# A change to a kernel

A Trainium2 kernel in raw Bass. Each change is traced through the code before it is run; then its result is given, and at the end why.

## The inputs

From the reference program:

~~~python
kernel_name = 'mk_adj_resnorm_d1_adj_r2_fb9445'
_drawn_inputs = setup_inputs
def setup_inputs(seed: int=0):
    np.random.seed(seed)
    _w = jnp.asarray
    def _rec_inputs():
        import jax
        import jax.numpy as jnp
        _gk = jax.random.key(seed)
        x = -9.806e-05 + 1 * jax.random.normal(jax.random.fold_in(_gk, 1), (4096, 64), jnp.float32)
        _w = (1.0 + jnp.arange(4096, dtype=jnp.float32)) ** (-0.5)
        _w = _w / _w.mean()
        _pij = jnp.clip(0.000488281 * _w[:, None] * _w[None, :], 0.0, 1.0)
        _a = jax.random.uniform(jax.random.fold_in(_gk, 2), (4096, 4096)) < _pij
        adj = _a.astype(jnp.int32)
        return (x, adj)
    x, adj = _rec_inputs()
    def _L0_gnn_setup():
        import jax, jax.numpy as jnp
        import numpy as np
        ALPHA = 0.2
        NEG_BIG = -9000000000000000.0
        key = jax.random.key(seed)
        k1, k2, k3, k4, k5 = jax.random.split(key, 5)
        N, M, F_in, F_out = (4096, 4096, 64, 64)
        item_embs = jax.random.normal(k1, (N, F_in), dtype=jnp.float32)
        entity_embs = jax.random.normal(k2, (M, F_in), dtype=jnp.float32)
        adj = jax.random.randint(k3, (N, M), 0, 2, dtype=jnp.int32)
        W = jax.random.normal(k4, (F_in, F_out), dtype=jnp.float32)
        a = jax.random.normal(k5, (2 * F_out, 1), dtype=jnp.float32)
        return {'item_embs': item_embs, 'entity_embs': entity_embs, 'adj': adj, 'W': W, 'a': a}
    _L0_gnn_all = _L0_gnn_setup()
    _L0_gnn_in = {k: v for k, v in _L0_gnn_all.items() if k in ('entity_embs', 'W', 'a')}
    del _L0_gnn_all
    return {'x': x, 'adj': adj, 'L0_gnn_entity_embs': _L0_gnn_in['entity_embs'], 'L0_gnn_W': _L0_gnn_in['W'], 'L0_gnn_a': _L0_gnn_in['a']}
def setup_inputs(seed=0):
    import zlib
    import numpy as np
    out = dict(_drawn_inputs(seed))
    spreads = {}
    factors = {}
    for name, (base, spread) in spreads.items():
        noise = np.random.default_rng([zlib.crc32(name.encode()), seed]).standard_normal(out[name].shape)
        drawn = base * np.exp(spread * noise) if base else spread * noise
        out[name] = jnp.asarray(drawn.astype(out[name].dtype))
    for name, factor in factors.items():
        out[name] = (out[name] * factor).astype(out[name].dtype)
    return out
~~~

## The kernel

This version passes the check below. Parts that the changes do not touch are left out, as marked.

~~~python
import numpy as np
import concourse.bass as bass
from concourse import mybir
from contextlib import ExitStack
P = 128
N, M, F = 4096, 4096, 64
SIZES = (4, 8, 8, 8, 4)
T = max(SIZES)
NG = len(SIZES)
TILE0 = [sum(SIZES[:g]) for g in range(NG)]
NT = N // P
NB = M // P
STEPS = NG * NB
PAIRS = STEPS // 2
GROUP_PAIRS = NB // 2
CHUNK = 4
CHUNKS = STEPS // CHUNK
LATE = NB // CHUNK - 1
RAWS = 8
RING = 44
SLOTS = 5
XS = 4
LAG = 3
TURNED = 4
CODES = 32
SPAN = 128.0
FLOOR = 100.0
LN2 = 0.6931471805599453
Q = 32
QUADS = P // Q
ALPHA = 0.2
CLEAR = 120.0
LEVELS = 84
ONE = 48
EPS = 1e-5
HIST_LAG = 3
HIST_END = 22
ACC_AT = 2
TURN_SUMS_AT = 5
TURN_BACK_AT = 10
ELU_AT = 14
SQUARE_AT = 21
HIST_COPY_AT = 23
SPREAD_AT = 24
DECODE_AT = 27
ROW_AT = 27
DROW_AT = 28
FEATURES_AT = 11
NONE_AT = (27, 29)
RESCALE_AT = 30
NONE = 40
FINISH_AT = {7: 0, 13: 1, 17: 2, 18: 3, 19: 4, 20: 5, 24: 6, 25: 7}
ROWS = N // 512
CODES_AT = 7
PART_AT = (8, 12)
ROWS_EARLY = (0, 1)
def attention_layernorm(nc, x, adj, ent_blocks, turned_in, weights_in, out):
    fp32, bf16, i32 = mybir.dt.float32, mybir.dt.bfloat16, mybir.dt.int32
    fp8, u8, u16, i16 = mybir.dt.float8e3, mybir.dt.uint8, mybir.dt.uint16, mybir.dt.int16
    ALU, ACT, AX = mybir.AluOpType, mybir.ActivationFunctionType, mybir.AxisListType
    def rows(a, g):
        part = a[P * TILE0[g]:P * (TILE0[g] + SIZES[g]), :]
        return part.rearrange("(p t) m -> p t m", p=P)
    ctx = ExitStack()
    with ctx:
        def sb(name, shape, dt):
            return ctx.enter_context(nc.sbuf_tensor(name, shape, dt))
        def ps(name, shape, dt):
            return ctx.enter_context(nc.psum_tensor(name, shape, dt))
        def sem(name):
            return ctx.enter_context(nc.semaphore(name))
# ... lines 72 to 85 left out
        identf = sb("identf", [P, P], fp32)
        stack = sb("stack", [P, 2, CODES], fp32)
        steps_k = sb("steps_k", [P, CODES], fp32)
        steps_key = sb("steps_key", [P, CODES], fp32)
# ... lines 90 to 124 left out
        p_scale = sb("p_scale", [P, 1], fp32)
# ... lines 126 to 132 left out
        share = sb("share", [P, Q], fp32)
# ... lines 134 to 145 left out
        acc = [ps(f"acc{i}", [P, 512], fp32) for i in range(2)]
# ... lines 147 to 160 left out
        stack_done = sem("stack_done")
# ... lines 162 to 178 left out
        p_mm = sem("p_mm")
        p_rows = sem("p_rows")
# ... lines 181 to 185 left out
        shift_step = sem("shift_step")
        bias_done = sem("bias_done")
# ... lines 188 to 217 left out
        last_done = sem("last_done")
        block = ctx.enter_context(nc.Block())
        def cols(g):
            return P * SIZES[g]
        def half(g):
            return SIZES[g] // 2
        def fourth(g):
            return -(-SIZES[g] // QUADS)
        def fourths(g):
            return [(k, t, min(fourth(g), SIZES[g] - t)) for k, t in enumerate(range(0, SIZES[g], fourth(g)))]
        def features_at(g, t):
            at = P * (t % half(g)) + F * (t // half(g))
            return slice(at, at + F)
        def none_half(g):
            return e[:, :, :].rearrange("p t f -> p (t f)")[:, 0:P * half(g)]
        def made_by(s):
            if s < 0:
                return GROUP_PAIRS
            first = NB - (RING - NB)
            return min(PAIRS, (s + RING) // 4 * 2 if s >= first else (GROUP_PAIRS + GROUP_PAIRS * s // first) // 2 * 2)
        def slot(j):
            return j % (RING // 2)
        def mask_made(engine, j):
            engine.wait_ge(mask_done, j + 1)
        def half_of(pair_tile, dtype, k, at, n):
            return pair_tile[:, at:at + n].bitcast(dtype).rearrange("p (n h) -> p n h", h=2)[:, :, k]
        @block.sync
        def _(sp):
            sp.dma_start(w_sb[:, :], weights_in).then_inc(w_in, 16)
            sp.dma_start(ent_nat[:, :, :], ent_blocks).then_inc(nat_in, 16)
            for g in range(NG):
                sp.dma_start(x_sb[:, TILE0[g]:TILE0[g] + SIZES[g], :], rows(x, g)).then_inc(x_in, 16)
            for g in range(NG):
                if g < NG - 1:
                    sp.wait_ge(y_done, g + 1)
                else:
                    sp.wait_ge(last_done, 1)
                sp.dma_start(rows(out, g), y[:, 0:SIZES[g], :]).then_inc(out_done, 16)
            sp.wait_ge(out_done, 16 * NG)
        @block.gpsimd
        def _(pool):
            def load(n):
                g, c = divmod(n, NB // CHUNK)
                if n >= RAWS:
                    pool.wait_ge(pair_mm, (n - RAWS + 1) * CHUNK // 2)
                first = CHUNK // 2 if n == LATE else CHUNK
                pool.dma_start(raw[:, n % RAWS, 0:SIZES[g], 0:P * first],
                               rows(adj, g)[:, :, P * CHUNK * c:P * (CHUNK * c + first)]).then_inc(adj_in[n % RAWS], 16)
                if n == LATE:
                    pool.dma_start(raw[:, n % RAWS, 0:SIZES[g], P * first:P * CHUNK],
                                   rows(adj, g)[:, :, P * (CHUNK * c + first):P * CHUNK * (c + 1)]).then_inc(late_in, 16)
            def deviation(g):
                n = SIZES[g]
                pool.wait_ge(var_done, g + 1)
                pool.tensor_tensor(rstd[:, 0:n], var[:, 0:n], mhalf[:, 0:n], ALU.pow).then_inc(rstd_done, 1)
# ... lines 273 to 275 left out
            pool.memset(ident[:, :], 0.0).then_inc(ident_done, 1)
            pool.memset(identf[:, :], 0.0).then_inc(ident_done, 1)
            pool.wait_ge(ident_done, 2)
            pool.affine_select(out=identf[:, :], in_=identf[:, :], compare_op=ALU.not_equal, fill=1.0,
# ... lines 280 to 289 left out
                    deviations += 1
            for g in range(deviations, NG):
                deviation(g)
        @block.scalar
        def _(act):
            act.wait_ge(const_done, 2)
            act.activation(rstd[:, :], mhalf[:, :], ACT.Exp)
            def place_entities(n):
                h, r = n % 2, NB // 4 * (n // 2)
                act.wait_ge(ent_mm, n + 1)
                dst = ent_sb[:, :, :].rearrange("p (r h) f -> p h r f", h=2)
                act.activation(dst[:, h, r:r + NB // 4, :], ordered[n][:, :].rearrange("p (r f) -> p r f", f=F),
                               ACT.Copy).then_inc(ent_placed, 1)
            def p_row(c):
                act.wait_ge(p_mm, c + 1)
                if c == 0:
                    act.wait_ge(bias_done, 3)
                act.activation(pb[:, 512 * c:512 * c + 512], acc[c % 2][:, :], ACT.Copy, scale=p_scale[:, :]).then_inc(p_rows, 1)
            def store_pair(j):
                i = 2 * j
                act.wait_ge(pair_mm, j + 1)
                if i >= RING:
                    act.wait_ge(x_done, (i - RING) // 2 + 1)
                n = cols(i // NB)
                act.copy(mask[:, slot(j), 0:n].bitcast(i32), pairs[j % TURNED][:, 0:n].bitcast(i32)).then_inc(mask_done, 1)
            def copy_hist(g):
                n = P * half(g)
                act.wait_ge(hist_mm, GROUP_PAIRS * (g + 1))
                if g >= 2:
                    act.wait_ge(turn_back_mm, g - 1)
                act.activation(hist_sb[:, 0:n], hist[:, 0:n], ACT.Copy).then_inc(hist_copied, 1)
            def weights(g, b):
                i = NB * g + b
                part = wts[:, i % SLOTS, 0:cols(g)]
                act.wait_ge(z_done, i + 1)
                act.activation(part, part, ACT.Exp, bias=q_bias[:, b:b + 1], scale=unit[:, :]).then_inc(w_done, 1)
            def elu(g):
                n = SIZES[g]
                act.wait_ge(att_done, g + 1)
                act.activation(e[:, 0:n, :], y[:, 0:n, :], ACT.Exp).then_inc(elu_done, 1)
            def features(g):
                act.wait_ge(turn_back_mm, g + 1)
                act.wait_ge(sums_taken, g + 1)
                if g:
                    act.wait_ge(out_done, 16 * g)
                for t in range(SIZES[g]):
                    ins = act.activation(y[:, t, :], misc[:, features_at(g, t)], ACT.Copy, scale=total[:, t:t + 1])
                ins.then_inc(feats_taken, 1)
            def rescale(g):
                act.wait_ge(rstd_done, g + 1)
                for t in range(SIZES[g]):
                    ins = act.activation(y[:, t, :], y[:, t, :], ACT.Copy, scale=rstd[:, t:t + 1])
                ins.then_inc(y_done, 1)
            def none_rows(g, k):
                n = P * half(g)
                if k:
                    act.wait_ge(none_mm, 2 * g + 1)
                elif g:
                    act.wait_ge(var_done, g)
                act.activation(none_half(g), drow[:, g % 2, n * k:n * k + n], ACT.Relu, scale=2.0 ** (1 - NONE),
                               bias=minus_one[:, :]).then_inc(none_done, 1)
            def squares(g):
                n = SIZES[g]
                act.wait_ge(centred, g + 1)
                act.activation(e[:, 0:n, :], y[:, 0:n, :], ACT.Square).then_inc(square_done, 1)
            def take_row(g):
                act.wait_ge(row_mm, g + 1)
                if g >= 2:
                    act.wait_ge(x_done, GROUP_PAIRS * (g - 1))
                act.activation(drow[:, g % 2, 0:cols(g)], row_ps[:, 0:cols(g)], ACT.Copy).then_inc(drow_done, 1)
            def take_acc(g):
                act.wait_ge(w_used, NB * (g + 1))
                if g:
                    act.wait_ge(turn_back_mm, g)
                act.wait_ge(spread_mm, min(g + 2, NG))
                rows_of_sums = Q * len(fourths(g))
                features_taken = act.activation(acc_sb[:, 0:P * half(g)], acc[0][:, 0:P * half(g)], ACT.Copy)
                if g + 1 < NG:
                    act.activation(wsum_sb[0:rows_of_sums, 0:P * fourth(g)], acc[1][0:rows_of_sums, 0:P * fourth(g)],
                                   ACT.Copy).then_inc(acc_free, 1)
                else:
                    features_taken.then_inc(acc_free, 1)
            for n in range(4):
                place_entities(n)
            for j in range(GROUP_PAIRS):
                store_pair(j)
                if j == CODES_AT:
                    act.wait_ge(offs_done, 2)
                    act.activation(codes[:, :, :], offs, ACT.Exp, bias=code_bias[:, :], scale=SPAN * LN2).then_inc(codes_done, 1)
            copy_hist(0)
            for c in range(len(ROWS_EARLY), ROWS):
                p_row(c)
            act.wait_ge(bias_done, 3)
            for g in range(NG):
                for b in range(NB):
                    s = NB * g + b
                    if g and b == ACC_AT:
                        take_acc(g - 1)
                    if g + 1 < NG and b == DROW_AT:
                        take_row(g + 1)
                    for j in range(made_by(s - 1), made_by(s)):
                        store_pair(j)
                    if g and b == FEATURES_AT:
                        features(g - 1)
                    if g and b == RESCALE_AT:
                        rescale(g - 1)
                    if b in NONE_AT:
                        none_rows(g, NONE_AT.index(b))
                    if g and b == ELU_AT:
                        elu(g - 1)
                    if g and b == SQUARE_AT:
                        squares(g - 1)
                    if g + 1 < NG and b == HIST_COPY_AT:
                        copy_hist(g + 1)
                    weights(g, b)
            take_acc(NG - 1)
            features(NG - 1)
            elu(NG - 1)
        @block.vector
        def _(dve):
            dve.memset(onesf[:, :], 1.0).then_inc(const_done, 1)
            dve.memset(mhalf[:, :], -0.5).then_inc(const_done, 1)
            dve.memset(code_bias[:, :], -FLOOR * LN2).then_inc(const_done, 1)
            dve.memset(minus_one[:, :], -1.0).then_inc(const_done, 1)
            dve.memset(share[:, :], M / P).then_inc(const_done, 1)
            dve.wait_ge(const_done, 1)
            dve.wait_ge(w_in, 16)
            dve.tensor_tensor(a_rep[:, :, :], onesf[0:F, :].unsqueeze(1).to_broadcast([F, 2, P]),
                              w_sb[:, 2 * F:2 * F + 2].unsqueeze(2).to_broadcast([F, 2, P]), ALU.mult).then_inc(rep_done, 1)
            dve.wait_ge(wa_mm, 1)
            dve.tensor_copy(wa_row[:, :, :], acc[0][:, 0:2 * F].rearrange("p (k f) -> p k f", f=F)).then_inc(wa_done, 1)
            dve.wait_ge(wa_done, 1)
            def q_columns():
                dve.wait_ge(nat_in, 16)
                dve.tensor_tensor(ent_wa2[:, :, :], ent_nat[:, :, :], wa_row[:, 1, :].unsqueeze(1).to_broadcast([P, NB, F]),
                                  ALU.mult).then_inc(qcol_step, 1)
                dve.wait_ge(qcol_step, 1)
                dve.tensor_reduce(q_nat[:, :], ent_wa2[:, :, :], AX.X, ALU.add).then_inc(qcol_step, 1)
                dve.wait_ge(qcol_step, 2)
                dve.tensor_reduce(qm[:, 0:1], q_nat[:, :], AX.X, ALU.max).then_inc(qm_done, 1)
                dve.tensor_scalar(qneg[:, :], q_nat[:, :], -1.0, None, ALU.mult).then_inc(qcol_step, 1)
                dve.wait_ge(qcol_step, 3)
                dve.tensor_reduce(qm[:, 1:2], qneg[:, :], AX.X, ALU.max).then_inc(qm_done, 1)
            def q_scale():
                dve.wait_ge(qm_mm, 1)
                dve.tensor_reduce(q_two[:, :], misc[0:2, 0:P], AX.X, ALU.max).then_inc(q_two_done, 1)
                dve.wait_ge(q_two_done, 1)
                dve.wait_ge(ident_done, 3)
                dve.tensor_scalar(q_diag[:, :], identf[0:2, 0:2], q_two[:, :], None, ALU.mult).then_inc(q_diag_done, 1)
                dve.wait_ge(q_order_mm, 1)
                dve.tensor_copy(qcol[:, :].rearrange("p (r h) -> p h r", h=2),
                                acc[1][:, 0:NB].rearrange("p (h r) -> p h r", h=2)).then_inc(q_ordered, 1)
                dve.wait_ge(qg_mm, 1)
                dve.tensor_copy(qg[:, :], misc[:, P:P + 2]).then_inc(qg_done, 1)
                dve.wait_ge(qg_done, 1)
                dve.tensor_tensor(qabs[:, :], qg[:, 0:1], qg[:, 1:2], ALU.max)
                dve.tensor_tensor(qrange[:, :], qg[:, 0:1], qg[:, 1:2], ALU.add).then_inc(q_step, 1)
                dve.wait_ge(q_step, 1)
                dve.tensor_scalar(margin[:, :], qrange[:, :], 0.01, 1e-6, ALU.mult, ALU.add).then_inc(q_step, 1)
                dve.wait_ge(q_step, 2)
                dve.scalar_tensor_tensor(margin[:, :], qabs[:, :], 1e-4, margin[:, :], ALU.mult, ALU.add).then_inc(q_step, 1)
                dve.wait_ge(q_step, 3)
                dve.tensor_tensor(qmin_neg[:, :], qg[:, 1:2], margin[:, :], ALU.add)
                dve.scalar_tensor_tensor(qrange[:, :], margin[:, :], 2.0, qrange[:, :], ALU.mult, ALU.add).then_inc(q_step, 1)
                dve.wait_ge(q_step, 4)
                dve.tensor_scalar(qstep[:, :], qrange[:, :], 1.0 / (CODES * SPAN), None, ALU.mult)
                dve.tensor_scalar(qrange[:, :], qrange[:, :], 1.0 / CODES, None, ALU.mult).then_inc(q_step, 1)
                dve.wait_ge(q_step, 5)
                dve.reciprocal(qinv[:, :], qrange[:, :])
                dve.scalar_tensor_tensor(qbase[:, :], qstep[:, :], FLOOR - 127.0, qmin_neg[:, :], ALU.mult,
                                         ALU.subtract).then_inc(q_step, 1)
                dve.wait_ge(q_step, 6)
                dve.wait_ge(q_ordered, 1)
                dve.tensor_scalar(key_slope[:, 0:1], qstep[:, :], -1.0, None, ALU.mult)
                dve.tensor_scalar(key_slope[:, 1:2], qstep[:, :], -ALPHA, None, ALU.mult)
                dve.tensor_scalar(place[:, :], qcol[:, :], qmin_neg[:, :], qinv[:, :], ALU.add, ALU.mult).then_inc(q_step, 1)
                dve.wait_ge(q_step, 7)
                dve.wait_ge(iota_done, 1)
                dve.tensor_tensor(offs, place[:, :].unsqueeze(2).to_broadcast([P, NB, CODES]),
                                  steps_k[:, :].unsqueeze(1).to_broadcast([P, NB, CODES]), ALU.subtract).then_inc(offs_done, 1)
                dve.wait_ge(offs_done, 1)
                dve.tensor_scalar(offs, offs, 1.0, None, ALU.min).then_inc(offs_done, 1)
                dve.tensor_scalar(steps_key[:, :], steps_k[:, :], SPAN, None, ALU.mult)
                for c in range(2):
                    dve.tensor_tensor(stack[:, c, :], identf[:, 2 * Q * c:2 * Q * c + Q], identf[:, 2 * Q * c + Q:2 * Q * c + 2 * Q],
                                      ALU.add).then_inc(stack_done, 1)
            def p_columns():
                dve.wait_ge(x_in, 16 * NG)
                dve.tensor_tensor(x_wa1[:, :, :], x_sb[:, :, :], wa_row[:, 0, :].unsqueeze(1).to_broadcast([P, NT, F]),
                                  ALU.mult).then_inc(pcol_step, 1)
                dve.wait_ge(pcol_step, 1)
                dve.tensor_reduce(pcol[:, :], x_wa1[:, :, :], AX.X, ALU.add).then_inc(pcol_step, 1)
                dve.wait_ge(pcol_step, 2)
                dve.tensor_reduce(p_top[:, :], pcol[:, :], AX.X, ALU.max).then_inc(p_top_done, 1)
            def p_highest():
                dve.wait_ge(p_top_mm, 1)
                dve.tensor_reduce(p_all[0:1, :], misc[0:1, 320:320 + P], AX.X, ALU.max).then_inc(p_all_done, 1)
            def find_shift():
                dve.wait_ge(p_all_mm, 1)
                dve.tensor_scalar(reach[:, :], misc[:, 448:449], qg[:, 0:1], 0.0, ALU.add, ALU.max).then_inc(shift_step, 1)
                dve.tensor_scalar(shift[:, :], qg[:, 0:1], ALPHA, CLEAR, ALU.mult, ALU.add).then_inc(shift_step, 1)
                dve.wait_ge(shift_step, 2)
                dve.scalar_tensor_tensor(shift[:, :], reach[:, :], 1 - ALPHA, shift[:, :], ALU.mult, ALU.add).then_inc(shift_step, 1)
                dve.wait_ge(shift_step, 3)
                dve.tensor_scalar(q_bias[:, :], qcol[:, :], shift[:, :], None, ALU.subtract).then_inc(bias_done, 1)
                dve.tensor_tensor(base_diff[:, :], shift[:, :], qbase[:, :], ALU.subtract).then_inc(shift_step, 1)
                dve.scalar_tensor_tensor(key_base[:, :], qbase[:, :], -ALPHA, shift[:, :], ALU.mult, ALU.add).then_inc(shift_step, 1)
                dve.scalar_tensor_tensor(span[:, :], qmin_neg[:, :], ALPHA, shift[:, :], ALU.mult, ALU.add).then_inc(shift_step, 1)
                dve.wait_ge(shift_step, 5)
                dve.tensor_scalar(p_base[:, :], pcol[:, :], ALPHA - 1, base_diff[:, :], ALU.mult, ALU.add).then_inc(shift_step, 1)
                dve.wait_ge(shift_step, 7)
                dve.reciprocal(span_inv[:, :], span[:, :]).then_inc(shift_step, 1)
                dve.tensor_scalar(unit[:, :], span[:, :], 1.0 / (3 * LEVELS), None, ALU.mult).then_inc(bias_done, 1)
                dve.wait_ge(shift_step, 8)
                dve.tensor_scalar(p_scale[:, :], span_inv[:, :], (1 - ALPHA) * 3 * LEVELS, None, ALU.mult).then_inc(bias_done, 1)
                dve.tensor_scalar(q_scaled[:, :], span_inv[:, :], (ALPHA - 1) * 3 * LEVELS, None, ALU.mult).then_inc(shift_step, 1)
                dve.tensor_scalar(level_of[:, :], span_inv[:, :], float(LEVELS), None, ALU.mult).then_inc(shift_step, 1)
                dve.wait_ge(shift_step, 9)
                dve.tensor_scalar(q_bend[:, :], qcol[:, :], q_scaled[:, :], None, ALU.mult).then_inc(shift_step, 1)
            def decode(g):
                m = SIZES[g]
                s = slice(TILE0[g], TILE0[g] + m)
                n = 8 * g
                found = misc[:, 0:CODES * m].rearrange("p (t k) -> p t k", k=CODES)
                key_of = lambda a: a[:, 0:m, :]
                dve.wait_ge(spread_mm, g + 1)
                dve.scalar_tensor_tensor(key_of(above), found, 0.0, steps_key[:, :].unsqueeze(1).to_broadcast([P, m, CODES]),
                                         ALU.is_gt, ALU.mult).then_inc(st_step, 1)
                dve.wait_ge(st_step, n + 1)
                dve.scalar_tensor_tensor(key_of(above), found.bitcast(i32), 2.0 ** -23, key_of(above), ALU.mult,
                                         ALU.add).then_inc(st_step, 1)
                dve.wait_ge(st_step, n + 2)
                dve.tensor_reduce(st[:, 3, 0:m].rearrange("p (c r) -> p r c", c=2),
                                  key_of(above).rearrange("p (r c) k -> p r c k", c=2), AX.X, ALU.max).then_inc(st_step, 1)
                dve.wait_ge(st_step, n + 3)
                if g == 0:
                    dve.wait_ge(shift_step, 11)
                dve.scalar_tensor_tensor(st[:, 0, 0:m], st[:, 3, 0:m], key_slope[:, 0:1], p_base[:, s], ALU.mult,
                                         ALU.add).then_inc(st_step, 1)
                dve.tensor_scalar(st[:, 1, 0:m], st[:, 3, 0:m], key_slope[:, 1:2], key_base[:, :], ALU.mult,
                                  ALU.add).then_inc(st_step, 1)
                dve.tensor_scalar(empty[:, s], st[:, 3, 0:m], 1.0, 2.0 ** NONE, ALU.is_le, ALU.mult).then_inc(st_step, 1)
                dve.wait_ge(st_step, n + 6)
                dve.tensor_tensor(st[:, 2, 0:m], st[:, 0, 0:m], st[:, 1, 0:m], ALU.min).then_inc(st_step, 1)
                dve.wait_ge(st_step, n + 7)
                dve.tensor_scalar(level[:, 0:m], st[:, 2, 0:m], level_of[:, :], LEVELS + 1.0, ALU.mult, ALU.min).then_inc(st_step, 1)
                dve.wait_ge(st_step, n + 8)
                if g:
                    dve.wait_ge(row_mm, g)
                dve.scalar_tensor_tensor(dcol[:, 0:m], level[:, 0:m], 3.0 / ONE, empty[:, s], ALU.mult,
                                         ALU.max).then_inc(d_done, 1)
            def take_row(g):
                dve.wait_ge(row_mm, g + 1)
                dve.tensor_copy(drow[:, g % 2, 0:cols(g)], row_ps[:, 0:cols(g)]).then_inc(drow_done, 1)
            def masked(j):
                i = 2 * j
                g, n = i // NB, cols(i // NB)
                mask_made(dve, j)
                dve.wait_ge(drow_done, g + 1)
                if i >= XS:
                    dve.wait_ge(z_done, i - XS + 2)
                dve.tensor_tensor(xm[:, j % (XS // 2), 0:n], mask[:, slot(j), 0:n], drow[:, g % 2, 0:n], ALU.mult).then_inc(x_done, 1)
            def exponents(g, b):
                i, n = NB * g + b, cols(g)
                if i >= SLOTS:
                    dve.wait_ge(w_used, i - SLOTS + 1)
                dve.wait_ge(x_done, i // 2 + 1)
                dve.scalar_tensor_tensor(wts[:, i % SLOTS, 0:n], pb[:, P * TILE0[g]:P * TILE0[g] + n], q_bend[:, b:b + 1],
                                         half_of(xm[:, i // 2 % (XS // 2), :], u8, b % 2, 0, n), ALU.max, ALU.add).then_inc(z_done, 1)
            fin = [0]
            def fin_wait():
                dve.wait_ge(fin_step, fin[0])
            def fin_inc(ins):
                fin[0] += 1
                ins.then_inc(fin_step, 1)
            def totals(g, sums):
                k, c, n = len(fourths(g)), fourth(g), SIZES[g]
                order = lambda a: a.rearrange("p (k c) -> p k c", c=c)
                dve.wait_ge(turn_sums_mm, g + 1)
                dve.reciprocal(order(total[:, 0:n]), sums[:, 0:QUADS * c].rearrange("p (c k) -> p k c", k=QUADS)[:, 0:k, :]
                               ).then_inc(sums_taken, 1)
            def finish(g, part):
                n = SIZES[g]
                y_g, e_g, x_gr = y[:, 0:n, :], e[:, 0:n, :], x_sb[:, TILE0[g]:TILE0[g] + n, :]
                spread = lambda a: a[:, 0:n].unsqueeze(2).to_broadcast([P, n, F])
                if part == 0:
                    totals(g, misc if g + 1 < NG else hist)
                elif part == 1:
                    dve.wait_ge(feats_taken, g + 1)
                    dve.tensor_tensor(y_g, y_g, x_gr, ALU.add).then_inc(att_done, 1)
                elif part == 2:
                    dve.wait_ge(att_done, g + 1)
                    dve.wait_ge(elu_done, g + 1)
                    fin_inc(dve.scalar_tensor_tensor(y_g, y_g, 0.0, x_gr, ALU.max, ALU.add))
                elif part == 3:
                    fin_wait()
                    fin_inc(dve.scalar_tensor_tensor(y_g, e_g, 1.0, y_g, ALU.min, ALU.add))
                elif part == 4:
                    fin_wait()
                    fin_inc(dve.tensor_reduce(mean[:, 0:n], y_g, AX.X, ALU.add))
                elif part == 5:
                    fin_wait()
                    dve.scalar_tensor_tensor(y_g, spread(mean), -1.0 / F, y_g, ALU.mult, ALU.add).then_inc(centred, 1)
                elif part == 6:
                    dve.wait_ge(square_done, g + 1)
                    fin_inc(dve.tensor_reduce(var[:, 0:n], e_g, AX.X, ALU.add))
                elif part == 7:
                    fin_wait()
                    dve.tensor_scalar(var[:, 0:n], var[:, 0:n], 1.0 / F, EPS, ALU.mult, ALU.add).then_inc(var_done, 1)
                else:
                    dve.wait_ge(centred, g + 1)
                    dve.wait_ge(rstd_done, g + 1)
                    dve.tensor_tensor(y_g, y_g, spread(rstd), ALU.mult).then_inc(last_done, 1)
            def finish_last():
# ... lines 604 to 606 left out
                pos = wts[:, 0, 0:n * F].rearrange("p (t f) -> p t f", f=F)
                dve.wait_ge(w_used, STEPS)
                dve.wait_ge(turn_sums_mm, g)
                dve.tensor_copy(wsum_sb[0:sums, 0:P * fourth(g)], acc[1][0:sums, 0:P * fourth(g)]).then_inc(last_wsum, 1)
                for part in (0, 1):
                    finish(g, part)
# ... lines 613 to 621 left out
                for part in (6, 7, 8):
                    finish(g, part)
            def p_row(c):
                dve.wait_ge(p_mm, c + 1)
                if c == ROWS_EARLY[0]:
                    dve.wait_ge(bias_done, 3)
                dve.tensor_scalar(pb[:, 512 * c:512 * c + 512], acc[c % 2][:, :], p_scale[:, :], None,
                                  ALU.mult).then_inc(p_rows_early, 1)
            def entity_part(k):
                f = slice(0, Q) if k == 0 else slice(Q, F)
                dve.tensor_reduce(ent_part[:, f], ent_nat[:, :, f].rearrange("p b f -> p f b"), AX.X, ALU.add).then_inc(part_done, 1)
            q_columns()
            q_scale()
            p_columns()
            p_highest()
            find_shift()
            for c in ROWS_EARLY:
                p_row(c)
            decode(0)
            take_row(0)
            masked(0)
            dve.wait_ge(p_rows, 1)
            for g in range(NG):
                for b in range(NB):
                    s = NB * g + b
                    if g and b in FINISH_AT:
                        finish(g - 1, FINISH_AT[b])
                    if g + 1 < NG and b == DECODE_AT:
                        decode(g + 1)
                    exponents(g, b)
                    if g == 0 and b in PART_AT:
                        entity_part(PART_AT.index(b))
                    if s == 2:
                        dve.wait_ge(p_rows, ROWS - len(ROWS_EARLY))
                    if b % 2 == 0 and s + 2 < STEPS:
                        masked(s // 2 + 1)
            finish_last()
        @block.tensor
        def _(pe):
            pe.wait_ge(w_in, 16)
            pe.wait_ge(rep_done, 1)
            for k in range(2):
                ins = pe.matmul(acc[0][:, F * k:F * k + F], a_rep[:, k, :], w_sb[:, 0:F], start=True, stop=True)
            ins.then_inc(wa_mm, 1)
            def order_entities(n):
                h, r = n % 2, NB // 4 * (n // 2)
                if n == 0:
                    pe.wait_ge(nat_in, 16)
                    pe.wait_ge(ident_done, 3)
                if n == 2:
                    pe.wait_ge(wa_done, 1)
                src = ent_nat[:, :, :].rearrange("p (r c) f -> p c r f", c=2)
                for c in range(2):
                    ins = pe.matmul(ordered[n][c * P // 2:(c + 1) * P // 2, :], identf[:, h::2], src[:, c, r:r + NB // 4, :],
                                    start=True, stop=True)
                ins.then_inc(ent_mm, 1)
            def q_highest():
                pe.wait_ge(qm_done, 2)
                pe.wait_ge(ent_placed, 4)
                pe.matmul(misc[0:2, 0:P], qm[:, :], identf[:, :], start=True, stop=True).then_inc(qm_mm, 1)
            def q_order():
                for h in range(2):
                    for c in range(2):
                        ins = pe.matmul(acc[1][c * P // 2:(c + 1) * P // 2, 16 * h:16 * h + 16], identf[:, h::2],
                                        q_nat[:, c::2], start=True, stop=True)
                ins.then_inc(q_order_mm, 1)
            def q_to_all():
                pe.wait_ge(q_diag_done, 1)
                pe.matmul(misc[:, P:P + 2], onesf[0:2, :], q_diag[:, :], start=True, stop=True).then_inc(qg_mm, 1)
            def p_row(c):
                pe.wait_ge(pcol_step, 2)
                if c - 2 in ROWS_EARLY:
                    pe.wait_ge(p_rows_early, c - 1)
                elif c >= 2:
                    pe.wait_ge(p_rows, c - 1 - len(ROWS_EARLY))
                for t in range(4):
                    ins = pe.transpose(acc[c % 2][:, P * t:P * t + P], pcol[:, 4 * c + t:4 * c + t + 1].to_broadcast([P, P]), identf[:, :])
                ins.then_inc(p_mm, 1)
            def p_highest():
                pe.wait_ge(p_top_done, 1)
                pe.matmul(misc[0:1, 320:320 + P], p_top[:, :], identf[:, :], start=True, stop=True).then_inc(p_top_mm, 1)
            def p_to_all():
                pe.wait_ge(p_all_done, 1)
                pe.matmul(misc[:, 448:449], onesf[0:1, :], p_all[0:1, :], start=True, stop=True).then_inc(p_all_mm, 1)
            def turn_pair(j):
                n = 2 * j // CHUNK
                pe.wait_ge(adj_in[n % RAWS], 16 * (n // RAWS + 1))
                if j == GROUP_PAIRS - 1:
                    pe.wait_ge(late_in, 16)
                if j >= TURNED:
                    mask_made(pe, j - TURNED)
                i = 2 * j
                at = P * (i % CHUNK)
                for t in range(SIZES[i // NB]):
                    ins = pe.transpose(pairs[j % TURNED][:, P * t:P * t + P], raw[:, n % RAWS, t, at:at + 2 * P].bitcast(bf16), ident[:, :])
                ins.then_inc(pair_mm, 1)
            def add_hist(j):
                g, pair = divmod(j, GROUP_PAIRS)
# ... lines 720 to 725 left out
                for k in range(2):
                    i = 2 * j + k
                    for c in range(2):
                        to = Q * (2 * c + k)
                        ins = pe.matmul(hist[to:to + Q, 0:n], codes[:, i % NB, :], half_of(mask[:, slot(j), :], fp8, k, n * c, n),
                                        start=(pair == 0), stop=(pair == GROUP_PAIRS - 1))
                ins.then_inc(hist_mm, 1)
            def spread_hist(g):
                pe.wait_ge(hist_copied, g + 1)
                pe.wait_ge(stack_done, 2)
                if g == 0:
                    pe.wait_ge(shift_step, 3)
                if g >= 2:
                    pe.wait_ge(feats_taken, g - 1)
                for r in range(half(g)):
                    ins = pe.matmul(misc[:, 2 * CODES * r:2 * CODES * r + 2 * CODES], hist_sb[:, P * r:P * r + P],
                                    stack[:, :, :].rearrange("p c k -> p (c k)"), start=True, stop=True)
                ins.then_inc(spread_mm, 1)
            def make_row(g):
                pe.wait_ge(d_done, g + 1)
                for t in range(SIZES[g]):
                    ins = pe.transpose(row_ps[:, P * t:P * t + P], dcol[:, t:t + 1].to_broadcast([P, P]), ident[:, :])
                ins.then_inc(row_mm, 1)
            def weigh(g, b):
                i = NB * g + b
                pe.wait_ge(w_done, i + 1)
                if i == 0:
                    pe.wait_ge(p_rows, ROWS - len(ROWS_EARLY))
                    pe.wait_ge(ent_placed, 4)
                if b == 0 and g:
                    pe.wait_ge(acc_free, g)
                part = wts[:, i % SLOTS, :]
                n = P * half(g)
                for k in range(2):
                    for f in range(2):
                        to = F * k + Q * f
                        pe.matmul(acc[0][to:to + Q, 0:n], ent_sb[:, b, Q * f:Q * f + Q], part[:, n * k:n * k + n],
                                  start=(b == 0), stop=(b == NB - 1))
                for k, t, m in fourths(g):
                    ins = pe.matmul(acc[1][Q * k:Q * k + Q, 0:P * m], onesf[:, 0:Q], part[:, P * t:P * t + P * m],
                                    start=(b == 0), stop=(b == NB - 1))
                ins.then_inc(w_used, 1)
            def add_none(g, k):
                n = P * half(g)
                pe.wait_ge(none_done, 2 * g + k + 1)
                if g == 0:
                    pe.wait_ge(part_done, 2)
                for f in range(2):
                    to = F * k + Q * f
                    pe.matmul(acc[0][to:to + Q, 0:n], ent_part[:, Q * f:Q * f + Q], none_half(g), start=False, stop=False)
                for q, t, m in fourths(g):
                    if t // half(g) == k:
                        at = P * (t - half(g) * k)
                        ins = pe.matmul(acc[1][Q * q:Q * q + Q, 0:P * m], share[:, :], none_half(g)[:, at:at + P * m],
                                        start=False, stop=False)
                ins.then_inc(none_mm, 1)
            def turn_sums(g):
                k = len(fourths(g))
                if g + 1 < NG:
                    pe.wait_ge(acc_free, g + 1)
                    pe.wait_ge(drow_done, g + 2)
                    to = misc
                else:
                    pe.wait_ge(last_wsum, 1)
                    pe.wait_ge(hist_copied, NG)
                    to = hist
                for c in range(fourth(g)):
                    ins = pe.matmul(to[:, QUADS * c:QUADS * c + k], wsum_sb[0:Q * k, P * c:P * c + P],
                                    identf[0:Q * k, 0:Q * k:Q], start=True, stop=True)
                ins.then_inc(turn_sums_mm, 1)
            def turn_back(g):
                if g + 1 < NG:
                    pe.wait_ge(sums_taken, g + 1)
                else:
                    pe.wait_ge(acc_free, NG)
                    pe.wait_ge(drow_done, NG)
                for t in range(half(g)):
                    ins = pe.transpose(misc[:, P * t:P * t + P], acc_sb[:, P * t:P * t + P], identf[:, :])
                ins.then_inc(turn_back_mm, 1)
            hists = [0]
            def hist_to(pair):
                while hists[0] < pair:
                    add_hist(hists[0])
                    hists[0] += 1
            for n in range(4):
                order_entities(n)
            pe.wait_ge(ident_done, 4)
            for j in range(GROUP_PAIRS):
                turn_pair(j)
                if j == 1:
                    q_highest()
                    q_order()
                    q_to_all()
                if j == 11:
                    p_highest()
                    p_to_all()
                if j == 13:
                    for c in ROWS_EARLY:
                        p_row(c)
                hist_to(min(j - 1, 3 * (j - 9)))
            hist_to(GROUP_PAIRS)
            p_row(2)
            p_row(3)
            spread_hist(0)
            p_row(4)
            p_row(5)
            make_row(0)
            for c in range(6, ROWS):
                p_row(c)
            for g in range(NG):
                for b in range(NB):
                    s = NB * g + b
                    if g and b == LAG - 1:
                        weigh(g - 1, NB - 1)
                    for j in range(made_by(s - 1), made_by(s)):
                        turn_pair(j)
                    hist_to(min(made_by(s), GROUP_PAIRS * (g + 2)) if b == HIST_END else made_by(s - HIST_LAG))
                    if g and b == TURN_SUMS_AT:
                        turn_sums(g - 1)
                    if g and b == TURN_BACK_AT:
                        turn_back(g - 1)
                    if s >= LAG and not (g and b == LAG - 1):
                        weigh(*divmod(s - LAG, NB))
                    if b - 1 in NONE_AT:
                        add_none(g, NONE_AT.index(b - 1))
                    if g + 1 < NG and b == SPREAD_AT:
                        spread_hist(g + 1)
                    if g + 1 < NG and b == ROW_AT:
                        make_row(g + 1)
            for i in range(STEPS - LAG, STEPS):
                weigh(*divmod(i, NB))
            turn_sums(NG - 1)
            turn_back(NG - 1)
def kernel(x, adj, L0_gnn_entity_embs, L0_gnn_W, L0_gnn_a):
    import concourse.bacc as bacc
    from concourse.bass_utils import run_bass_kernel_spmd
    x, adj, ent = np.asarray(x), np.asarray(adj), np.asarray(L0_gnn_entity_embs)
    w, a = np.asarray(L0_gnn_W), np.asarray(L0_gnn_a)
    parts = [x[P * a:P * (a + n)].reshape(P, n, F).transpose(2, 1, 0).reshape(F, P * n) for a, n in zip(TILE0, SIZES)]
    xT = np.concatenate(parts, axis=1)
    ent_blocks = ent.reshape(NB, P, F).transpose(1, 0, 2)
    turned_in = np.concatenate([ent.T, xT], axis=0)
    weights_in = np.concatenate([w.T, w.T, a.reshape(2, F).T], axis=1)
# ... lines 869 to 871 left out
    args = {k: nc.dram_tensor(f"{k}_dram", v.shape, mybir.dt.from_np(v.dtype), kind="ExternalInput").ap()
            for k, v in arrays.items()}
    out = nc.dram_tensor("out_dram", (N, F), mybir.dt.float32, kind="ExternalOutput").ap()
# ... lines 875 to 878 left out
~~~

## The check

Each version is built for the chip and then run in the instruction-level simulator with its race detector on. The run must end, and the outputs must be finite and agree with the reference within bounds. A version can fail by a data race, a semaphore race, a deadlock, NaN or inf, wrong values, a read of memory that it has not written, or a refusal by the build. The simulator fills memory that was never written with NaN and refuses most reads of bytes that still belong to an earlier tile. The race detector takes semaphore waits and drains, with what follows from them, as order. Queue order serves between TensorE's matmuls and transposes, except in the row-tile case below; on another engine it does not order a compute instruction's write after an earlier compute instruction's read, whatever the distance. It also counts as data races, when nothing orders them, two engines on one PSUM bank and 32-partition quadrant, reads included; two matmuls from different row tiles of one tiling mode into one bank and quadrant; and two Pool instructions in which different Q7 cores both read or both write the same 16 partitions, the cores being counted from each operand's start partition. A wait on an engine's compute instruction covers its earlier compute instructions. Most reads of SBUF or PSUM bytes last written under another tensor's name are refused, padding included.

## Change 1, to the kernel above

~~~diff
--- before.py
+++ after.py
@@ -2,9 +2,10 @@
 import concourse.bass as bass
 from concourse import mybir
 from contextlib import ExitStack
+import itertools
 P = 128
 N, M, F = 4096, 4096, 64
-SIZES = (4, 8, 8, 8, 4)
+SIZES = (2, 6, 8, 8, 8)
 T = max(SIZES)
 NG = len(SIZES)
 TILE0 = [sum(SIZES[:g]) for g in range(NG)]
@@ -51,9 +52,16 @@
 NONE = 40
 FINISH_AT = {7: 0, 13: 1, 17: 2, 18: 3, 19: 4, 20: 5, 24: 6, 25: 7}
 ROWS = N // 512
-CODES_AT = 7
+CODES_AT = 11
+HIST_FROM = 11
 PART_AT = (8, 12)
-ROWS_EARLY = (0, 1)
+ROWS_EARLY = (0,)
+LATER = (3, 0, 0, 0, 0)
+PACE = {2: 0.72, 4: 1.03, 6: 1.42, 8: 1.8}
+FIRST_STEP = 31.0
+FIRST_LOAD = 11.5
+LOAD_TILE = 0.3125
+DECODING = 5.0
 def attention_layernorm(nc, x, adj, ent_blocks, turned_in, weights_in, out):
     fp32, bf16, i32 = mybir.dt.float32, mybir.dt.bfloat16, mybir.dt.int32
     fp8, u8, u16, i16 = mybir.dt.float8e3, mybir.dt.uint8, mybir.dt.uint16, mybir.dt.int16
@@ -230,11 +238,24 @@
             return slice(at, at + F)
         def none_half(g):
             return e[:, :, :].rearrange("p t f -> p (t f)")[:, 0:P * half(g)]
+        def planned():
+            landed = list(itertools.accumulate((LOAD_TILE * SIZES[j // GROUP_PAIRS] for j in range(PAIRS)), initial=FIRST_LOAD))[1:]
+            made, now = [], FIRST_STEP
+            for s in range(STEPS):
+                g, b = divmod(s, NB)
+                if b == 0 and g:
+                    now = max(now, landed[GROUP_PAIRS * (g + 1) - 1] + DECODING)
+                now += PACE[SIZES[g]]
+                room = min(PAIRS, (s + RING) // 4 * 2)
+                here = sum(t <= now for t in landed) // 2 * 2
+                n = max(GROUP_PAIRS, made[-1] if made else 0, min(room, here))
+                if b >= HIST_END + LATER[g]:
+                    n = max(n, min(PAIRS, GROUP_PAIRS * (g + 2)))
+                made.append(n)
+            return made
+        plan = planned()
         def made_by(s):
-            if s < 0:
-                return GROUP_PAIRS
-            first = NB - (RING - NB)
-            return min(PAIRS, (s + RING) // 4 * 2 if s >= first else (GROUP_PAIRS + GROUP_PAIRS * s // first) // 2 * 2)
+            return plan[s] if s >= 0 else GROUP_PAIRS
         def slot(j):
             return j % (RING // 2)
         def mask_made(engine, j):
@@ -385,7 +406,7 @@
                     s = NB * g + b
                     if g and b == ACC_AT:
                         take_acc(g - 1)
-                    if g + 1 < NG and b == DROW_AT:
+                    if g + 1 < NG and b == DROW_AT + LATER[g]:
                         take_row(g + 1)
                     for j in range(made_by(s - 1), made_by(s)):
                         store_pair(j)
@@ -399,7 +420,7 @@
                         elu(g - 1)
                     if g and b == SQUARE_AT:
                         squares(g - 1)
-                    if g + 1 < NG and b == HIST_COPY_AT:
+                    if g + 1 < NG and b == HIST_COPY_AT + LATER[g]:
                         copy_hist(g + 1)
                     weights(g, b)
             take_acc(NG - 1)
@@ -469,10 +490,6 @@
                                   steps_k[:, :].unsqueeze(1).to_broadcast([P, NB, CODES]), ALU.subtract).then_inc(offs_done, 1)
                 dve.wait_ge(offs_done, 1)
                 dve.tensor_scalar(offs, offs, 1.0, None, ALU.min).then_inc(offs_done, 1)
-                dve.tensor_scalar(steps_key[:, :], steps_k[:, :], SPAN, None, ALU.mult)
-                for c in range(2):
-                    dve.tensor_tensor(stack[:, c, :], identf[:, 2 * Q * c:2 * Q * c + Q], identf[:, 2 * Q * c + Q:2 * Q * c + 2 * Q],
-                                      ALU.add).then_inc(stack_done, 1)
             def p_columns():
                 dve.wait_ge(x_in, 16 * NG)
                 dve.tensor_tensor(x_wa1[:, :, :], x_sb[:, :, :], wa_row[:, 0, :].unsqueeze(1).to_broadcast([P, NT, F]),
@@ -481,6 +498,10 @@
                 dve.tensor_reduce(pcol[:, :], x_wa1[:, :, :], AX.X, ALU.add).then_inc(pcol_step, 1)
                 dve.wait_ge(pcol_step, 2)
                 dve.tensor_reduce(p_top[:, :], pcol[:, :], AX.X, ALU.max).then_inc(p_top_done, 1)
+                dve.tensor_scalar(steps_key[:, :], steps_k[:, :], SPAN, None, ALU.mult)
+                for c in range(2):
+                    dve.tensor_tensor(stack[:, c, :], identf[:, 2 * Q * c:2 * Q * c + Q], identf[:, 2 * Q * c + Q:2 * Q * c + 2 * Q],
+                                      ALU.add).then_inc(stack_done, 1)
             def p_highest():
                 dve.wait_ge(p_top_mm, 1)
                 dve.tensor_reduce(p_all[0:1, :], misc[0:1, 320:320 + P], AX.X, ALU.max).then_inc(p_all_done, 1)
@@ -646,7 +667,7 @@
                     s = NB * g + b
                     if g and b in FINISH_AT:
                         finish(g - 1, FINISH_AT[b])
-                    if g + 1 < NG and b == DECODE_AT:
+                    if g + 1 < NG and b == DECODE_AT + LATER[g]:
                         decode(g + 1)
                     exponents(g, b)
                     if g == 0 and b in PART_AT:
@@ -774,10 +795,11 @@
                     to = F * k + Q * f
                     pe.matmul(acc[0][to:to + Q, 0:n], ent_part[:, Q * f:Q * f + Q], none_half(g), start=False, stop=False)
                 for q, t, m in fourths(g):
-                    if t // half(g) == k:
-                        at = P * (t - half(g) * k)
-                        ins = pe.matmul(acc[1][Q * q:Q * q + Q, 0:P * m], share[:, :], none_half(g)[:, at:at + P * m],
-                                        start=False, stop=False)
+                    t0, t1 = max(t, half(g) * k), min(t + m, half(g) * (k + 1))
+                    if t0 < t1:
+                        at = P * (t0 - half(g) * k)
+                        ins = pe.matmul(acc[1][Q * q:Q * q + Q, P * (t0 - t):P * (t1 - t)], share[:, :],
+                                        none_half(g)[:, at:at + P * (t1 - t0)], start=False, stop=False)
                 ins.then_inc(none_mm, 1)
             def turn_sums(g):
                 k = len(fourths(g))
@@ -816,19 +838,15 @@
                     q_highest()
                     q_order()
                     q_to_all()
-                if j == 11:
-                    p_highest()
-                    p_to_all()
-                if j == 13:
-                    for c in ROWS_EARLY:
-                        p_row(c)
-                hist_to(min(j - 1, 3 * (j - 9)))
+                hist_to(min(j - 1, 3 * (j - HIST_FROM)))
             hist_to(GROUP_PAIRS)
-            p_row(2)
-            p_row(3)
+            p_highest()
+            p_to_all()
+            for c in range(2):
+                p_row(c)
             spread_hist(0)
-            p_row(4)
-            p_row(5)
+            for c in range(2, 6):
+                p_row(c)
             make_row(0)
             for c in range(6, ROWS):
                 p_row(c)
@@ -839,7 +857,7 @@
                         weigh(g - 1, NB - 1)
                     for j in range(made_by(s - 1), made_by(s)):
                         turn_pair(j)
-                    hist_to(min(made_by(s), GROUP_PAIRS * (g + 2)) if b == HIST_END else made_by(s - HIST_LAG))
+                    hist_to(min(made_by(s), GROUP_PAIRS * (g + 2)) if b == HIST_END + LATER[g] else made_by(s - HIST_LAG))
                     if g and b == TURN_SUMS_AT:
                         turn_sums(g - 1)
                     if g and b == TURN_BACK_AT:
@@ -848,9 +866,9 @@
                         weigh(*divmod(s - LAG, NB))
                     if b - 1 in NONE_AT:
                         add_none(g, NONE_AT.index(b - 1))
-                    if g + 1 < NG and b == SPREAD_AT:
+                    if g + 1 < NG and b == SPREAD_AT + LATER[g]:
                         spread_hist(g + 1)
-                    if g + 1 < NG and b == ROW_AT:
+                    if g + 1 < NG and b == ROW_AT + LATER[g]:
                         make_row(g + 1)
             for i in range(STEPS - LAG, STEPS):
                 weigh(*divmod(i, NB))
~~~

### Trace

1. The hunks in order.
- `SIZES` becomes (2, 6, 8, 8, 8). So `half` is 1, 3, 4, 4, 4, `fourth` is 1, 2, 2, 2, 2, and `TILE0` is 0, 2, 8, 16, 24.
- `CODES_AT` goes 7 to 11, `HIST_FROM` = 11 is new, and `ROWS_EARLY` shrinks to (0,). `LATER` and the pacing constants are new.
- `planned()` replaces the formula of `made_by`.
- ACT `take_row`/`copy_hist`, DVE `decode`, and PE `hist_to`/`spread_hist`/`make_row` move by `LATER[g]`, which is 3 steps in group 0 only.
- `steps_key` and `stack` (with `stack_done`) move from `q_scale` to the end of `p_columns`.
- `add_none` splits a fourth at the half boundary (acc[1]).
- PE `p_highest`/`p_to_all` move behind all of group 0's histogram matmuls. Rows 0 and 1 follow, then `spread_hist(0)`, rows 2 to 5, `make_row(0)`, and rows 6 and 7.

2. Shapes. For 6 tiles, `fourths` gives (0,0,2), (1,2,2), (2,4,2). `totals` views 6 as k=3, c=2, which fits. For 2 tiles it gives (0,0,1), (1,1,1), with k=2, c=1. `none_half` for 8 tiles is 512 columns, equal to T*F. The last group's `pos` uses n*F = 512 columns if n is 8 (its definition is left out), inside `wts`' slot. `hist` uses 512 fp32 columns, one bank. Shapes close.

3. `add_none` at g=1. For k=0, t=0 gives t0,t1 = 0,2, and t=2 gives 2,3 with `at` = 256 and acc[1] columns 0:128 of quadrant 1. For k=1, t=2 gives 3,4 with `at` = 0 and columns 128:256; t=4 gives 4,6 with `at` = 128. Each tile is added exactly once. For 2, `t0` runs 0,1 then 1,2. With start=False the has_written bits stand from b=0, so these add. Correct.

4. Does moving `stack` and `steps_key` lose an order? `identf` and `steps_k` were waited for in `q_scale` (`ident_done` 3, `iota_done` 1), earlier on the same queue. PE reads `stack` after `pe.wait_ge(stack_done, 2)`. DVE reads `steps_key` after `spread_mm` 1, which follows `stack_done` 2, and that covers the earlier DVE write. Closed.

5. Could the start of the histogram deadlock? At j=12 PE reaches `hist_to(min(11, 3))`. Codes are made by ACT after `store_pair(11)`, which needs `pair_mm` 12, given by `turn_pair(11)` already issued. `offs_done` 2 needs DVE `q_scale`, fed by PE at j==1. No cycle there. `add_hist`'s waits are partly left out.

6. The plan. `room` at s is (s+44)//4*2. Forced values: g=0, b=25: 32 against room 34; g=1, b=22 (s=54): 48 against 48; g=2, s=86: 64 against 64. The ring bound holds: the highest i is at most s+42, needing `x_done` at most s/2, and DVE issues `masked(s//2+1)` ahead of that.

7. Late places in group 0. At s=30 DVE runs `decode(1)`, `exponents(0,30)`, then `masked(16)`, which waits `drow_done` 2. ACT's `take_row(1)` stands at b=31, before `weights(31)`, and of `z_done` needs only 31 before it. PE's `make_row(1)` at b=30 needs `d_done` 2 from `decode(1)`, and the `add_none(0,1)` ahead of it needs `none_done` 2 from b=29. All are available, so these steps proceed.

8. PSUM hand-over for the moved rows. PE `p_row(0)` and `p_row(1)` write acc[0] and acc[1] after `pcol_step` 2, which covers the earlier DVE reads of `wa_row` and `qcol`. For c=2: `c - 2 in ROWS_EARLY`, so it waits `p_rows_early` 1. For c=3: 1 is not in (0,), so it waits `p_rows` 3-1-1 = 1, ACT's row 1. For c=4 it waits `p_rows` 2, row 2. The bank counts are right, and DVE's and PE's `ROWS - len(ROWS_EARLY)` = 7 matches ACT's rows 1 to 7.

9. What orders `p_scale` for ACT's first row? The loop is `for c in range(len(ROWS_EARLY), ROWS)`, so the first trip is now c=1. Its lines are `act.wait_ge(p_mm, c + 1)`, i.e. 2, then `if c == 0: act.wait_ge(bias_done, 3)`, which is skipped, then the activation with `scale=p_scale[:, :]`. The trailing `act.wait_ge(bias_done, 3)` stands after the whole loop.

10. Does `p_mm` 2 imply the scale through PE? PE's `p_row(1)` waits `pcol_step` 2 only. Ahead of it on PE are `p_to_all` (waits `p_all_done` 1) and the histogram. `p_scale` is written in DVE's `find_shift`, which itself begins with `dve.wait_ge(p_all_mm, 1)`, so it comes after the last DVE event that PE has seen. PE's `shift_step` 3 wait is in `spread_hist(0)`, after row 1, and 3 is short of the `p_scale` write anyway.

11. Does any earlier ACT wait help? ACT has waited `const_done`, `ent_mm`, `pair_mm`, `offs_done`, and `hist_mm` 16 in `copy_hist(0)`. None follows `find_shift`. Before the change ACT's first row was c=2, whose `p_mm` 3 came after PE's `p_rows_early` 1. That came after DVE's row 0 behind `bias_done` 3, and that chain carried the scale. With one early row, c=1 has no such link; only c=2 and above keep it.

12. Consequence. ACT's read of `p_scale` and DVE's `dve.tensor_scalar(p_scale[:, :], ...)` have no ordering path. Which runs first depends on eight PE transposes against a DVE chain of about ten small instructions with waits. If ACT wins, the scale is never-written bytes. If DVE wins, the values are right but the pair stays unordered.

13. Forecast. The `p_scale` write and ACT's row 1 read race on every schedule, early in the kernel, before the main loop. A read of the unwritten scale is possible but depends on timing. No cycle and no shape fault was found in the printed lines. A data race is the expected first failure.

Verdict before the run: it fails with a data race (chance of passing: 4 in 100).

### Result

The version failed with a data race.

~~~text
RaceCondition: Single-core race (core 0)
READ(p_scale) without proper synchronization with prior op WRITE(p_scale) which is DVE instruction #49, but this READ is only synchronized with DVE instructions through #38.
Prior Instruction I-974 : DVE TensorScalarPtr wait:S[shift_step]>=8 out=[dt.float32@p_scale_set:[[1, 128], [1, 1]]] in=[dt.float32@span_inv_set:[[1, 128], [1, 1]], 201.60000000000002] op0=AluOpType.mult reverse0=False op1=AluOpType.bypass reverse1=False apply_transpose=False is_tensor_scalar_addr=False is_scalar_tensor_tensor=False is_tensor_tensor_scan=False negate_second_output=False  update:S[bias_done]++1
Current Instruction I-214 : ACT Activation wait:S[p_mm]>=2 out=[dt.float32@pb_set+512:[[4096, 128], [1, 512]]] in=[dt.float32@acc1_set:[[512, 128], [1, 512]], 0, dt.float32@p_scale_set:[[1, 128], [1, 1]], 0] func=ActivationFunctionType.Copy  update:S[p_rows]++1
~~~

## Trying a fix

Step 9 found it: ROWS_EARLY = (0,) makes c=1 ACT's first row, so the c == 0 guard skips bias_done 3. I-214 waits only p_mm 2; I-974, the p_scale write, gives the third bias_done, past DVE #38. The guard must follow len(ROWS_EARLY).

~~~diff
--- before.py
+++ after.py
@@ -324,5 +324,5 @@
             def p_row(c):
                 act.wait_ge(p_mm, c + 1)
-                if c == 0:
+                if c == len(ROWS_EARLY):
                     act.wait_ge(bias_done, 3)
                 act.activation(pb[:, 512 * c:512 * c + 512], acc[c % 2][:, :], ACT.Copy, scale=p_scale[:, :]).then_inc(p_rows, 1)
~~~

ACT's row 1 now waits for the third bias_done, given by the p_scale write itself; later rows follow it. DVE reaches that write after p_all_mm 1, which PE gives before row 0, so the wait closes no cycle. DVE's row 0 is ordered before exponents through p_rows_early, row_mm and take_row(0). What remains is a fault hidden behind this early stop, most likely where the plan meets the left-out add_hist and Pool lines. Chance of passing: 85 in 100.

The patched version passed the check.

The run confirms that ACT's wait for `bias_done` 3 orders its first row and that no second fault that this check finds hid behind the stop; the patched version was not run on a chip. The patch cures the fault and gives up nothing of the change. Moving the wait that stands after ACT's row loop in front of it would serve as well. The forecast's risk in `add_hist` and the Pool lines was a guess at left-out lines.

## Why change 1 failed

The rule comes from the check's terms and from the Trainium skill's overview: engines run in parallel and only semaphores order them. In the passing kernel the guard was just as inert, but ACT began with row 2, and PE's wait for DVE's row 0 carried the order. On a chip, an unwritten or stale scale could reach `pb[:, 512:1024]`.

The trace in hindsight. The forecast of a data race was right. Step 9 decided it by finding the guard that does not fire on ACT's new first trip; step 10 showed that PE's path ends before `find_shift`, and step 11 named the lost link. The patched version passed with the new sizes, the plan, the split fourths, the moved `stack` and the delayed steps of group 0 left as they were, so the check found no fault in them. The read of the unwritten scale that step 12 held possible was not seen in a run. Steps 2 and 5 touched left-out lines and said so; the finding did not rest on them.

To carry over. When a change alters which loop trip an engine runs first, check whether each guard keyed to a fixed index fires on that trip; where it does not, trace through the other engines whether the order that the old first trip inherited still reaches the new one.
